# A change to a kernel

A Trainium2 kernel in Tile. Each change is traced through the code before it is run; then its result is given, and at the end why.

## The kernel

This version passes the check below. Parts that the changes do not touch are left out, as marked.

~~~python
from contextlib import ExitStack
import numpy as np
import concourse.bass as bass
import concourse.tile as tile
from concourse import mybir
F32 = mybir.dt.float32
F16 = mybir.dt.float16
BF16 = mybir.dt.bfloat16
F8 = mybir.dt.float8e5
I32 = mybir.dt.int32
U32 = mybir.dt.uint32
AF = mybir.ActivationFunctionType
# ... lines 13 to 15 left out
B, C, H, W = 4, 96, 64, 64
L = H * W
DI, NS, R, KG = 192, 16, 6, 4
D2 = DI - 128
T = 1024
NT = L // T
CH = 512
NCH = L // CH
NR = CH // W
PW = W + 2
# ... lines 26 to 33 left out
def prepare(x, **w):
# ... lines 35 to 73 left out
    dtw = np.concatenate([w["L0_conv_dt_w"], w["L0_conv_dt_b"][:, :, None]], axis=2)
# ... lines 75 to 110 left out
    cen = (np.eye(DI) - 1.0 / DI).astype(f)
# ... lines 112 to 119 left out
    yy, xx = np.divmod(np.arange(L).reshape(32, 128).T, W)
    ki, kj = np.divmod(np.arange(9), 3)
# ... lines 122 to 137 left out
class Step:
    def __init__(self, work, wait=0.0, holds=0, new=False, takes="", frees=""):
        self.work, self.wait, self.holds, self.new = work, wait, holds, new
        self.takes, self.frees = takes.split(), frees.split()
def cost(pe=0.0, dve=0.0, act=0.0, pool=0.0, **more):
    return Step((pe, dve, act, pool), **more)
def wait(us=0.0, **more):
    return Step((0.0,) * 4, us, **more)
NOTHING = wait()
BLOCKED = object()
PE, DVE, ACT, POOL = range(4)
# ... lines 149 to 152 left out
class Clock:
    def __init__(self):
        self.ends = [0.0] * 4
        self.own = 0.0
# ... lines 157 to 159 left out
    def now(self):
        return max(self.ends[DVE], self.due) if self.own is None else self.own
    def unit(self, scanned):
        self.due += PACE
        self.idle, self.beside = max(scanned, self.due), 0.0
    def has_room(self, work, ready):
        now = self.now()
        idle = self.idle if self.own is None else self.own
        if self.own is None and work[DVE] and self.beside >= BESIDE:
            return False
        first = next((e for e in (PE, ACT, DVE, POOL) if work[e]), None)
        if ready > (now if first is None else max(self.ends[first], idle)):
            return False
        return all(not w or e <= now + a for w, e, a in zip(work, self.ends, AHEAD))
    def precede(self, work):
        if self.enter and work[DVE] and self.own is None and self.entered + MARGIN <= self.ends[DVE]:
            self.enter()
    def add(self, engine, us, ready):
        self.ends[engine] = max(self.ends[engine], ready) + us
        return self.ends[engine]
    def queue(self, step, ready):
        end = ready
        for engine in (PE, ACT):
            if step.work[engine]:
                end = self.add(engine, step.work[engine], end)
        ends = [end]
        for engine in (DVE, POOL):
            if step.work[engine]:
                ends.append(self.add(engine, step.work[engine], end))
        self.beside += step.work[DVE]
        return max(ends) + step.wait
class Chain:
    def __init__(self, steps, ready):
# ... lines 193 to 199 stand in the diff
    while True:
        if more and len(active) < width:
            steps = next(chains, None)
            if steps is None:
                more = False
            else:
                active.append(Chain(steps, clock.now()))
                continue
        if not active:
            break
# ... lines 210 to 216 stand in the diff
            if clock.has_room(known.get((chain.kind, chain.done), (1.0,) * 4), chain.ready):
                break
        else:
            yield BLOCKED
            continue
        for tag in chain.takes:
            free[tag] -= 1
        clock.precede(known.get((chain.kind, chain.done), (0.0,) * 4))
        step = next(chain.steps, None)
        if step is None:
            net.hold(-chain.holds)
            active.remove(chain)
            end = max(end, chain.ready)
            continue
        for tag in step.frees:
            free[tag] += 1
        known[chain.kind, chain.done] = step.work
        chain.ready = clock.queue(step, chain.ready)
        chain.done += 1
        net.hold(step.holds - chain.holds)
        chain.holds, chain.new, chain.takes = step.holds, step.new, step.takes
        yield None
    yield wait(max(0.0, end - clock.now()))
class Stream:
    def __init__(self, net, work):
        self.net, self.work, self.ready, self.over, self.piped = net, work, 0.0, False, False
        self.held = 0
    def step(self):
        net = self.net
        net.stream = self
# ... lines 247 to 251 left out
        if step is False:
            self.over = True
            return False
        self.piped = step is None or step is BLOCKED
        if isinstance(step, Step):
            self.ready = net.clock.queue(step, net.clock.now())
        return step is not BLOCKED
class Net:
    def __init__(self, ctx, tc, ins):
        self.tc, self.nc, self.ins = tc, tc.nc, ins
        nc = self.nc
        self.const = ctx.enter_context(tc.tile_pool(name="const", bufs=1))
        self.dram = ctx.enter_context(tc.tile_pool(name="scratch", bufs=1, space=DRAM))
        self.psum = ctx.enter_context(tc.tile_pool(name="mm", bufs=3, space=PSUM))
        for name in ("vecs", "ident", "cen96", "grp3", "add4"):
            setattr(self, name, self.load(name, self.const))
        self.to_row = {}
        for n in (C, DI):
# ... lines 270 to 276 left out
        self.exp_and_log()
# ... lines 278 to 281 left out
    def load(self, name, pool, tag=None):
        src = self.ins[name]
        t = pool.tile(list(src.shape), F32, name="w_" + name, tag=tag or "w_" + name)
        self.nc.sync.dma_start(t, src)
        return t
    def vec(self, col, n=128, p0=0):
        return self.vecs[p0 : p0 + n, col : col + 1]
    def mm(self, name, p=128):
        own = self.own_banks and self.stream is self.streams[0]
        return (self.own_banks if own else self.psum).tile([128, CH], F32, name=name, tag="mm")[:p]
    def has_bank(self):
        if self.own_banks:
            return self.stream.held < (5 if self.stream is self.streams[0] else 3)
# ... lines 295 to 297 left out
    def exp_and_log(self):
        self.nc.scalar.preload_act_table_set("natural_log_exp_and_others")
    def in_program_order(self):
        last = {}
        why = mybir.DependencyInfo(mybir.DependencyClass.NoSync, mybir.DependencyReason.DATA)
        for ins in list(self.nc.cur_bb.bb.instructions):
            if not ins.is_executable:
                continue
            if ins.engine in last:
                self.tc.add_manual_dep(ins, last[ins.engine], why, reason="program order")
            last[ins.engine] = ins.name
    def inv_sqrt_steps(self, out, var, tmp, p):
        nc, eps = self.nc, self.eps[:p]
        nc.scalar.activation(out, var, AF.Ln, bias=eps)
        nc.scalar.activation(out, out, AF.Exp, scale=-0.5)
        nc.scalar.activation(tmp, out, AF.Square)
        yield cost(act=1.9)
# ... lines 315 to 317 left out
        yield cost(dve=2.2)
    def inv_sqrt(self, out, var, tmp, p):
        for _ in self.inv_sqrt_steps(out, var, tmp, p):
# ... lines 321 to 330 left out
        yield cost(dve=0.4)
# ... lines 332 to 334 left out
        yield cost(pe=0.3)
# ... lines 336 to 341 left out
        yield cost(dve=1.6)
# ... lines 343 to 345 left out
        yield cost(pe=0.3)
# ... lines 347 to 349 left out
    def centred(self, x, cen, dst, key, pool, bias=None):
        nc = self.nc
        var = self.mm(f"lnv{key}")
        self.hold(1)
        sqs = {}
        def chain(j):
            yield wait(new=True, takes="sq")
            cs = slice(j * CH, (j + 1) * CH)
            pc = self.mm(f"lnc{key}_{j}")
            nc.tensor.matmul(pc, lhsT=cen, rhs=x[:, cs], start=True, stop=True)
            pc = pc[:C]
            sq = sqs[j] = pool.tile([C, CH], F32, name=f"lnq{key}_{j}", tag="lnq", bufs=4)
            d, view = dst(j)
            if bias is None:
                nc.scalar.activation(sq, pc, AF.Square)
                nc.scalar.copy(d, view(pc))
            else:
                nc.scalar.activation(sq, pc, AF.Square, bias=bias)
                nc.scalar.activation(d, view(pc), AF.Identity, bias=bias)
            yield cost(pe=1.1, act=1.2, frees=f"v{j // 4}")
        def sums(r):
            yield wait(takes=f"v{r}")
# ... lines 372 to 379 left out
            yield cost(pe=1.3, frees="sq sq sq sq")
        def chains():
            for r in range(2):
                for q in range(4):
                    yield chain(4 * r + q)
                yield sums(r)
        yield from pipe(self, chains(), 5, every=-99, sq=4, v0=-3, v1=-3)
# ... lines 387 to 390 left out
    def spread(self, rstd, j, n, key):
        pb = self.mm(f"lnb{key}_{j}")
# ... lines 393 to 397 left out
class Unit:
    def __init__(self, b, k, step, g, i, q):
# ... lines 400 to 407 left out
        self.ts = slice(self.j * T, (self.j + 1) * T)
        self.bc = self.du = None
    def along(self, t):
        return t[:, ::-1] if self.back else t
class Layer0:
    def __init__(self, ctx, net, x1):
        self.net, self.x1 = net, x1
        tc, nc, ins = net.tc, net.nc, net.ins
        wp = ctx.enter_context(tc.tile_pool(name="l0w", bufs=1))
        for name in ("fold", "al", "ds"):
            setattr(self, name, net.load(name, wp))
# ... lines 419 to 425 left out
        self.wc_d = net.dram.tile([C, 9, 256], F32, name="wc_d")
        self.rep = wp.tile([128, 4, 128], BF16, name="rep16")
        self.minus = wp.tile([128, 128], BF16, name="minus")
        nc.vector.tensor_scalar_mul(self.minus, net.ident, -1.0)
        with tc.tile_pool(name="l0prep", bufs=1) as tp:
            nc.vector.tensor_copy(self.rep, net.load("rep", tp))
            w_in = net.load("w_in", tp)
            cw = tp.tile([C, 9, 256], F32, name="cwr")
            nc.sync.dma_start(cw, ins["cw"].partition_broadcast(C))
            nc.vector.tensor_mul(cw, cw, w_in[:, :256].unsqueeze(1).to_broadcast([C, 9, 256]))
            nc.sync.dma_start(self.wc_d, cw)
        dram = net.dram
        self.u_d = [dram.tile([DI, L], F32, name=f"u{b}") for b in range(B)]
        self.z_d = [dram.tile([DI, L], F32, name=f"z{b}") for b in range(B)]
        self.de_d = [dram.tile([KG, DI, L], F32, name=f"de{b}") for b in range(B)]
        self.du_d = [dram.tile([KG, 3, DI, L], BF16, name=f"du{b}") for b in range(B)]
        self.bc_d = [dram.tile([KG, 2 * NS, L], F32, name=f"bcd{b}") for b in range(B)]
        self.y_d = [dram.tile([KG, DI, L], F32, name=f"y{b}") for b in range(B)]
        self.sp = ctx.enter_context(tc.tile_pool(name="l0s", bufs=2))
        self.banks = ctx.enter_context(ExitStack())
        self.ps = self.banks.enter_context(tc.tile_pool(name="l0q", bufs=1, space=PSUM))
# ... lines 447 to 452 stand in the diff
        with tc.tile_pool(name=f"l0u{b}", bufs=1) as up:
            us = []
            yield from self.inputs(b, up, us)
            with tc.tile_pool(name=f"l0b{b}", bufs=1) as sm:
                xp_a, xp_c = (net.load(q, sm) for q in ("xp_a", "xp_c"))
                dtw = net.load("dtw", sm)
# ... lines 459 to 488 stand in the diff
                nc.gpsimd.memset(edge, 0.0)
            yield wait(4.0)
            stats = []
            yield from net.group_norm_stats(x, sm, f"0_{b}", stats)
            mean, rstd = stats
            cen = sm.tile([C, 128], F32, name=f"cen{b}", tag="cen", bufs=1)
            nc.vector.tensor_scalar_mul(cen, net.cen96, rstd)
            yield cost(dve=0.3)
            net.hold(1)
            pb = net.mm(f"cb{b}")
            nc.tensor.matmul(pb[:, 0:1], lhsT=cen, rhs=mean, start=True, stop=True)
            bias = sm.tile([C, 1], F32, name=f"cenb{b}", tag="cenb", bufs=1)
            nc.scalar.mul(bias, pb[:C, 0:1], -1.0)
            net.hold(-1)
            yield cost(pe=0.3, act=0.3)
            yield from net.centred(x, cen, lambda j: (rows(pad, j), as_rows), f"0_{b}", sm, bias)
            rs = net.rstd
            def chain(j):
                pb = net.spread(rs, 32 * (j % 4) + j // 4, C, f"0_{b}")
                yield cost(pe=1.2, holds=1)
                r = rows(pad, j)
                nc.vector.tensor_mul(r, r, as_rows(pb))
                yield cost(dve=0.7)
# ... lines 512 to 575 stand in the diff
            px = net.mm(f"px{b}_{q}_{j}")
            nc.tensor.matmul(px, lhsT=xp_a[:, q, :], rhs=ua, start=True, stop=False)
            yield cost(pe=1.3, holds=1)
# ... lines 579 to 586 stand in the diff
    def steps(self, b, ks, j, us, dtw, sm, xdbl):
        net = self.net
        nc = net.nc
        cs = slice(j * CH, (j + 1) * CH)
        tk = f"{b}_{j}_" + "".join(str(k) for k in ks)
        both = len(ks) == 2
        def tile_of(name, bufs):
            return sm.tile([128, CH], F32, name=f"{name}{tk}", tag=name, bufs=bufs)
        yield wait(new=True, takes="ex lw")
        pd = net.mm(f"pd{tk}")
        for k in ks:
            q = k % 2
            o, m = (pd[64 * q : 64 * q + 64], slice(128, DI)) if both else (pd, slice(0, 128))
            nc.tensor.matmul(o, lhsT=dtw[:, k, m], rhs=xdbl[q, j], start=True, stop=True)
        ex = tile_of("ex", 3)
        nc.scalar.activation(ex, pd, AF.Abs)
        nc.scalar.activation(ex, ex, AF.Exp, scale=-1.0)
        lw, w1 = tile_of("lw", 1), tile_of("w1", 1)
        nc.scalar.activation(lw, ex, AF.Ln, bias=net.one)
        nc.scalar.activation(w1, ex, AF.Identity, bias=net.one)
        yield cost(pe=2.2 if both else 1.1, act=2.7, holds=1, takes="rl")
        rl = tile_of("rl", 2)
        nc.vector.scalar_tensor_tensor(w1, w1, -1.0, ex, ALU.add, ALU.subtract)
        yield cost(dve=0.7, holds=1)
        nc.gpsimd.tensor_sub(lw, lw, w1)
# ... lines 612 to 618 stand in the diff
                us[1][:, j * NR : (j + 1) * NR, :],
            )
        else:
            nc.vector.tensor_mul(ex, rl, us[2 if both else 0][:, cs])
        parts = ((0, 64, ks[0], 128), (64, 128, ks[1], 128)) if both else ((0, 128, ks[0], 0),)
        for p0, p1, k, c0 in parts:
            nc.sync.dma_start(self.de_d[b][k][c0 : c0 + p1 - p0, cs], rl[p0:p1])
        yield cost(dve=0.7, takes="du", frees="rl")
        du = sm.tile([128, 3, CH], BF16, name=f"du{tk}", tag="du", bufs=2)
        nc.scalar.copy(du[:, 0, :], ex)
        yield cost(act=0.6, new=True)
        pr = net.mm(f"pr{tk}")
        nc.tensor.matmul(pr, lhsT=net.ident, rhs=ex, start=True, stop=False)
        nc.tensor.matmul(pr, lhsT=self.minus, rhs=du[:, 0, :], start=False, stop=True)
        nc.scalar.copy(du[:, 1, :], pr)
        yield cost(pe=1.5, act=0.6, holds=1, frees="ex")
        nc.tensor.matmul(
            pr, lhsT=self.minus, rhs=du[:, 1, :], start=False, stop=True, skip_group_check=True
        )
        nc.scalar.copy(du[:, 2, :], pr)
        yield cost(pe=0.4, act=0.6)
        for p0, p1, k, c0 in parts:
            dst = self.du_d[b][k][:, c0 : c0 + p1 - p0, cs]
            nc.sync.dma_start(dst.rearrange("s c t -> c s t"), du[p0:p1])
        self.ready.update((b, k, both, j) for k in ks)
        yield wait(frees="du")
    def scan(self):
# ... lines 646 to 652 stand in the diff
            for q in range(2)
        ]
        ahead = 5
        loaded = 0
        clock = self.net.clock
        def at(m):
            return units[m] if 0 <= m < len(units) else None
        def made(u):
            return all(
                (u.b, u.k, both, 2 * u.j + h) in self.ready for both in (False, True) for h in range(2)
            )
        for n in range(len(units) + 7):
            for m in range(loaded, min(n + ahead + 1, len(units))):
                while not made(units[m]):
                    yield False
            if n == 0:
                while loaded < ahead:
                    self.fetch(units[loaded], units[loaded - 1] if loaded else None)
                    loaded += 1
                self.decay(at(0))
                self.decay(at(1))
# ... lines 674 to 676 left out
            for period, tick, load in ((24, 12, self.fetch_step), (8, 2, self.fetch_block)):
                u = at(n - n % period + period)
                if n % period == tick and u is not None and made(u):
                    load(u)
            for stage, m in ((self.inflow, n + 1), (self.decay, n + 2)):
                if at(m) is not None:
                    stage(at(m))
            if n % 2 == 1 and at(n - 5) is not None:
# ... lines 685 to 688 left out
            if at(n) is not None:
                self.recur(at(n), at(n - 6).summed if n >= 6 else 0.0)
            if at(n - 2) is not None:
                self.weigh(at(n - 2))
            if n % 2 == 0 and at(n - 6) is not None and at(n - 6).i == 3:
                self.settle(at(n - 6))
            if n % 2 == 1 and at(n - 7) is not None and at(n - 7).i == 3:
                self.store(at(n - 7))
            clock.unit(self.scanned[1])
            self.next = at(n + 1)
            if self.next is not None:
# ... lines 700 to 703 left out
    def fetch(self, u, before):
        sp, nc = self.sp, self.net.nc
        b, k, j, g, ts = u.b, u.k, u.j, u.g, u.ts
        c0 = 64 * g
        halves = [slice(j * T + h * CH, j * T + (h + 1) * CH) for h in range(2)]
        if not u.first_of_step:
            u.bc = before.bc
        elif u.bc is None:
            self.fetch_step(u)
        if u.first_of_step and u.step == 0:
            u.state = sp.tile([128, DI // D8], F32, name=f"st{u.key}", tag="st")
        else:
            u.state = before.state
        if not u.first_of_block:
            u.du, u.sums = before.du, before.sums
        else:
            u.sums = {"add": None}
            if u.du is None:
                self.fetch_block(u)
        if u.i == 1 and u.s == 1 and (k == 0 or u.back):
            add = u.sums["add"] = sp.tile([128, CH], F32, name=f"ad{u.key}", tag="ad", bufs=1)
            src = self.y_d[b][k - 2] if u.back else self.u_d[b]
            for h in range(2):
                nc.scalar.dma_start(add[64 * h : 64 * h + 64], src[c0 : c0 + 64, halves[h]])
        self.net.clock.add(ACT, 0.6, self.scanned[1])
        u.da = sp.tile([128, T], F32, name=f"da{u.key}", tag="da", bufs=6)
        src = self.de_d[b][k][c0 + D8 * u.s : c0 + D8 * u.s + D8, ts]
# ... lines 731 to 736 left out
    def fetch_block(self, u):
        u.du = []
        for q in range(2):
            t = self.sp.tile([96, T], BF16, name=f"du{u.key}_{q}", tag=f"du{q}")
            c0 = 64 * u.g + 32 * q
            self.net.nc.sync.dma_start(t, self.du_d[u.b][u.k][:, c0 : c0 + 32, u.ts])
            u.du.append(t)
    def decay(self, u):
        u.decayed = self.net.clock.add(ACT, 1.15, 0.0)
        a = u.k * (DI // D8) + u.n
        self.net.nc.scalar.activation(u.da, u.da, AF.Exp, scale=self.al[:, a : a + 1])
    def inflow(self, u):
        u.spread = self.net.clock.add(PE, 0.8, self.scanned[1])
# ... lines 750 to 764 left out
    def recur(self, u, free):
        nc, clock = self.net.nc, self.net.clock
        self.scanned = (self.scanned[1], clock.add(DVE, 2.33, max(u.decayed, free)))
        u.hh = self.sp.tile([128, T], F32, name=f"hh{u.key}", tag="hh", bufs=6)
        first = 0.0 if u.step == 0 else u.state[:, u.n : u.n + 1]
# ... lines 770 to 778 left out
    def total(self, u, v):
# ... lines 780 to 782 left out
        if u.i == 0:
            py = u.sums["py"] = self.ps.tile([128, CH], F32, name=f"py{u.key}", tag="py")
            if u.sums["add"] is not None:
                m = self.net.ident if u.back else self.skip[:, u.g, :]
                for q in range(4):
                    qs = slice(32 * q, 32 * q + 32)
                    nc.tensor.matmul(py[qs], lhsT=m[:, qs], rhs=u.sums["add"], start=True, stop=False)
        py = u.sums["py"]
# ... lines 791 to 804 left out
    def store(self, u):
        yb = u.sums["yb"]
        c0 = 64 * u.g
# ... lines 808 to 812 left out
    def behind(self, b):
        net = self.net
        tc, nc, ins = net.tc, net.nc, net.ins
        HB = 2
        while not all((b, 3, j) in self.summed for j in range(NT)):
            yield BLOCKED
        with (
            tc.tile_pool(name=f"l0o{b}", bufs=1, side="right") as big,
            tc.tile_pool(name=f"l0c{b}", bufs=2, side="right") as op,
        ):
            cen_a, cen_c, wo_a, wo_c = (net.load(q, big) for q in ("cen_a", "cen_c", "wo_a", "wo_c"))
            for j0 in range(NCH - HB, -1, -HB):
                if j0 % (NCH // 2) == NCH // 2 - HB:
# ... lines 826 to 832 left out
                    yield wait(4.0)
# ... lines 834 to 840 left out
                def centred(i):
                    j = j0 + i
                    cs = slice(j * CH, (j + 1) * CH)
# ... lines 844 to 848 left out
                    yield wait(5.0)
# ... lines 850 to 853 left out
                    for g, (o, c0, n) in enumerate(((ca, 0, 128), (cc, 128, D2))):
                        pc = net.mm(f"pc{g}{b}_{j}")
# ... lines 856 to 859 left out
                        pc = pc[:n]
# ... lines 861 to 877 left out
                def gated(i):
                    j = j0 + i
                    cs = slice(j * CH, (j + 1) * CH)
# ... lines 881 to 909 left out
class Layer1:
    def __init__(self, ctx, net, x1, x2):
        self.net, self.x1, self.x2 = net, x1, x2
# ... lines 913 to 915 left out
    def cleared(self):
        tc, nc = self.net.tc, self.net.nc
        with tc.tile_pool(name="l1z", bufs=1, side="right") as zp:
# ... lines 919 to 921 left out
            for v in self.views:
                for lo in (0, GW - 2):
                    nc.sync.dma_start(v[lo : lo + 2].rearrange("y x d -> x y d"), zero)
                    yield wait(6.0)
                    nc.sync.dma_start(v[:, lo : lo + 2], zero)
                    yield wait(6.0)
    def image(self, b):
        tc = self.net.tc
        with tc.tile_pool(name=f"l1i{b}", bufs=1, side="right") as ix:
# ... lines 931 to 936 left out
    def before(self, b, idx, wt):
        net = self.net
        tc, nc = net.tc, net.nc
        with tc.tile_pool(name=f"l1o{b}", bufs=1, side="right") as keep:
            om = keep.tile([128, 32, 27], F32, name=f"om{b}", tag="om")
            yield from self.offsets(b, om)
            yield from self.positions(b, om, idx, wt)
    def offsets(self, b, om):
        net = self.net
        tc, nc = net.tc, net.nc
        with tc.tile_pool(name=f"l1a{b}", bufs=1, side="right") as pre:
# ... lines 948 to 950 left out
            pad = pre.tile([C, PW, PW], F32, name=f"pad1_{b}", tag="pad")
            for edge in (pad[:, 0, :], pad[:, PW - 1, :], pad[:, :, 0], pad[:, :, PW - 1]):
                nc.gpsimd.memset(edge, 0.0)
            yield wait(4.0)
# ... lines 955 to 960 left out
            def filled(j):
                cs = slice(j * CH, (j + 1) * CH)
# ... lines 963 to 971 left out
            def chunk(j):
                r0 = j * NR
                po = net.mm(f"po{b}_{j}")
                for k in range(9):
                    dy, dx = divmod(k, 3)
# ... lines 977 to 1003 left out
                for q in range(4):
                    dy, dx = divmod(q, 2)
# ... lines 1006 to 1009 left out
                yield wait(frees="pix")
            yield from pipe(self.net, (chunk(j) for j in range(NCH)), 3, oc=1, pix=2)
    def positions(self, b, om, idx, wt):
        net = self.net
        tc, nc = net.tc, net.nc
        with tc.tile_pool(name=f"l1p{b}", bufs=1, side="right") as pre:
            base = net.load("base", pre)
            yield wait(4.0)
# ... lines 1018 to 1056 left out
    def sample(self, b, idx, wt):
        net = self.net
        tc, nc = net.tc, net.nc
        with tc.tile_pool(name=f"l1g{b}", bufs=1, side="right") as gp:
# ... lines 1061 to 1063 left out
            def taps(t, k0):
                yield wait(takes="g")
                key = f"{b}_{t}_{k0}"
                j, q = divmod(t, 2)
                cs = slice(j * 256, (j + 1) * 256)
                g = gp.tile([128, 3, 4 * C], F32, name=f"g{key}", tag="g", bufs=6)
                for k in range(3):
# ... lines 1071 to 1077 left out
                    yield cost(pool=1.5, wait=7.0 * (k == 2))
# ... lines 1079 to 1086 left out
                if added:
                    weights = wt[:, 9 * t + k0 : 9 * t + k0 + 3, :].unsqueeze(3).to_broadcast([128, 3, 4, C])
# ... lines 1089 to 1092 left out
                first = q == 0 and k0 == 0
# ... lines 1094 to 1125 left out
                yield wait(frees="xo")
            chains = (taps(t, k0) for t in range(4 * NCH) for k0 in (0, 3, 6))
            yield from pipe(self.net, chains, 8, g=6, st=1, xo=1)
class Fourier:
    def __init__(self, ctx, net):
        tc, nc, ins = net.tc, net.nc, net.ins
        self.net = net
        wp = ctx.enter_context(tc.tile_pool(name="l2w", bufs=1))
# ... lines 1134 to 1139 left out
        self.rows = wp.tile([128, DI], F32, name="rows")
# ... lines 1141 to 1145 left out
    def prepare(self, tp):
        net = self.net
        nc, ins = net.nc, net.ins
# ... lines 1149 to 1154 left out
        yield wait(6.0)
# ... lines 1156 to 1164 left out
        yield cost(dve=1.6)
# ... lines 1166 to 1171 left out
        yield cost(dve=1.6)
    def one_matrix(self, d, matrix, key):
        nc = self.net.nc
        def chain(c0):
            pt = self.net.mm(f"f{key}_{c0}").rearrange("p (c j) -> p c j", j=64)
            for c in range(8):
                for part in range(2):
                    nc.tensor.matmul(
                        pt[64 * part : 64 * part + 64, c, :],
                        lhsT=d[:, :, c0 + c],
                        rhs=matrix[:, 64 * part : 64 * part + 64],
                        start=True,
                        stop=True,
                    )
                if c == 3:
                    yield cost(pe=1.1, holds=1)
            nc.scalar.copy(d[:, :, c0 : c0 + 8], pt.rearrange("p c j -> p j c"))
            yield cost(pe=1.1, act=0.7)
        yield from pipe(self.net, (chain(c0) for c0 in range(0, C, 8)), 2)
    def run(self, b, t):
        net = self.net
        tc, nc = net.tc, net.nc
        with tc.tile_pool(name=f"l2b{b}", bufs=1) as big:
            tl = big.tile([C + 1, L], F32, name=f"tl{b}", tag="tl")
            nc.gpsimd.memset(tl[C:], 1.0)
            with tc.tile_pool(name=f"l2n{b}", bufs=2) as pool:
                yield from normed(net, t, tl, f"2_{b}", pool)
            tv = tl.rearrange("c (n1 n2) -> c n1 n2", n2=64)
            with tc.tile_pool(name=f"l2s{b}", bufs=2) as pool:
                for g in range(2):
                    yield from self.half(f"{b}_{g}", g, tv, t, pool, pool)
    def half(self, key, g, tv, t, pool, big):
        net = self.net
# ... lines 1205 to 1207 left out
        rows = self.rows[:, ch].unsqueeze(1).to_broadcast([128, 4, C])
        def hidden(m):
# ... lines 1210 to 1221 left out
            if m == 0:
                for p in (0, 64):
                    first = d[p : p + 1, 0, :]
                    nc.vector.tensor_add(first, first, self.rbib[p : p + 1, ch])
            yield cost(dve=0.6)
        yield from pipe(self.net, (hidden(m) for m in range(0, 64, 4)), 3)
        yield from self.one_matrix(d, self.dft1, f"1_{key}")
        def second(k):
            m2 = pool.tile([128, 4, 128], F32, name=f"m2{key}_{k}", tag="m2", bufs=4)
            nc.sync.dma_start(m2, net.ins["dft2"][:, k : k + 4, :])
            yield wait(5.0, new=True)
# ... lines 1233 to 1237 left out
        yield from pipe(self.net, (second(k) for k in range(0, 64, 4)), 4)
        yield from self.one_matrix(d, self.idft1, f"2_{key}")
        to = t.rearrange("c (n1 n2) -> c n2 n1", n2=64)
        def last(m):
            m2 = pool.tile([128, 8, 64], F32, name=f"i2{key}_{m}", tag="m2", bufs=4)
            nc.sync.dma_start(m2, net.ins["idft2"][:, m : m + 8, :])
            yield wait(5.0, new=True, takes="yt")
# ... lines 1245 to 1255 left out
        yield from pipe(self.net, (last(m) for m in range(0, 64, 8)), 4, yt=1)
def normed(net, t, tl, key, pool):
# ... lines 1258 to 1261 left out
    def chain(j):
        cs = slice(j * CH, (j + 1) * CH)
        pb = net.spread(rs, 32 * (j % 4) + j // 4, C, key)
        yield cost(pe=1.2, holds=1)
        net.nc.vector.tensor_mul(tl[:C, cs], tl[:C, cs], pb)
        yield cost(dve=0.7)
    yield from pipe(net, (chain(j) for j in range(NCH)), 3)
class Ffn:
    def __init__(self, ctx, net, n, b1, b2):
        nc, tc = net.nc, net.tc
        self.net, self.n = net, n
        wp = ctx.enter_context(tc.tile_pool(name=f"f{n}w", bufs=1))
# ... lines 1274 to 1278 left out
        self.bias = wp.tile([128, 4], F32, name=f"bias{n}")
        nc.vector.tensor_copy(self.bias, q)
    def prepare(self, tp):
        net, n = self.net, self.n
        w1, w2 = net.load(f"f{n}w1", tp), net.load(f"f{n}w2", tp)
        yield wait(6.0)
        net.nc.gpsimd.tensor_copy(self.w1, w1, saturate=False)
        net.nc.gpsimd.tensor_copy(self.w2, w2, saturate=False)
        yield cost(pool=1.5)
    def run(self, b, t):
        net, n = self.net, self.n
        tc, nc = net.tc, net.nc
        with tc.tile_pool(name=f"fb{n}_{b}", bufs=1) as big, tc.tile_pool(name=f"fs{n}_{b}", bufs=2) as pool:
            tl = big.tile([C, L], F32, name=f"fl{n}_{b}", tag="tl")
            yield from normed(net, t, tl, f"f{n}_{b}", pool)
            def chunk(j):
                yield wait(takes="xq")
                cs = slice(j * CH, (j + 1) * CH)
# ... lines 1297 to 1310 left out
                if net.own_banks:
                    for g in range(3):
                        bias = self.bias[:, g : g + 1]
                        nc.vector.tensor_scalar(h16[:, g], h16[:, g], bias, 0.0, ALU.add, ALU.max)
                    yield cost(dve=1.5, takes="h8")
                else:
                    for g in range(3):
                        nc.scalar.activation(h16[:, g], h16[:, g], AF.Relu, bias=self.bias[:, g : g + 1])
                    yield cost(act=2.1, takes="h8")
                h8 = pool.tile([128, 3, CH], F8, name=f"h8{key}", tag="h8")
                if net.own_banks:
                    nc.vector.tensor_copy(h8, h16, saturate=False)
                    yield cost(dve=1.0, new=True, takes="o16", frees="h16")
                else:
                    nc.gpsimd.tensor_copy(h8, h16, saturate=False)
                    yield cost(pool=1.5, new=True, takes="o16", frees="h16")
                po = net.mm(f"po{key}")
# ... lines 1328 to 1331 left out
                if net.own_banks:
                    yield cost(pe=1.3, act=0.6, frees="h8")
                    nc.vector.tensor_scalar_add(o16, o16, self.bias[:C, 3:4])
                else:
                    nc.scalar.activation(o16, o16, AF.Identity, bias=self.bias[:C, 3:4])
                    yield cost(pe=1.3, act=1.3, frees="h8")
                nc.vector.tensor_add(t[:, cs], t[:, cs], o16)
                yield cost(dve=1.0, frees="o16")
            yield from pipe(self.net, (chunk(j) for j in range(NCH)), 4, xq=2, h16=2, h8=2, o16=2)
class LinearAttention:
    def __init__(self, ctx, net):
        self.net = net
        wp = ctx.enter_context(net.tc.tile_pool(name="l3w", bufs=1))
        self.wkv, self.wqT, self.wff, self.heads = (net.load(q, wp) for q in ("wkv", "wqT", "wff", "heads"))
    def run(self, b, t):
        net = self.net
        tc, nc = net.tc, net.nc
        with tc.tile_pool(name=f"l3b{b}", bufs=1) as big, tc.tile_pool(name=f"l3s{b}", bufs=2) as pool:
            tl = big.tile([C + 1, L], F32, name=f"tl3{b}", tag="tl")
# ... lines 1351 to 1353 left out
            pa = net.mm(f"pa{b}", C)[:, :C]
            def keys_and_values(m):
                pk = net.mm(f"pk{b}_{m}")[:, : 2 * C].rearrange("p (s c) -> p s c", c=C)
# ... lines 1357 to 1362 left out
            yield from pipe(self.net, (keys_and_values(m) for m in range(32)), 3)
# ... lines 1364 to 1367 left out
            p1 = net.mm(f"p1{b}", C)[:, :128]
# ... lines 1369 to 1372 left out
            p2 = net.mm(f"p2{b}", C + 1)[:, :128]
# ... lines 1374 to 1377 left out
            def chunk(j):
                cs = slice(j * CH, (j + 1) * CH)
                po = net.mm(f"p3{b}_{j}")
                nc.tensor.matmul(po, lhsT=m2, rhs=tl[:, cs], start=True, stop=True)
                yield cost(pe=1.0, holds=1)
                nc.vector.scalar_tensor_tensor(t[:, cs], po[:C], net.vec(V_BFF, C), t[:, cs], ALU.add, ALU.add)
                yield cost(dve=0.8)
            yield from pipe(self.net, (chunk(j) for j in range(NCH)), 3)
class Layers23:
    def __init__(self, ctx, net, x2, out):
        self.net, self.x2, self.out = net, x2, out
# ... lines 1389 to 1392 left out
    def prepare(self):
        with self.net.tc.tile_pool(name="l23t", bufs=1) as tp:
            for layer in (self.ffn2, self.ffn3, self.fourier):
                yield from layer.prepare(tp)
    def image(self, b):
        net = self.net
        while b not in self.net.sampled:
            yield BLOCKED
        with net.tc.tile_pool(name=f"t{b}", bufs=1) as tp:
            t = tp.tile([C, L], F32, name=f"t{b}", tag="t")
            net.nc.sync.dma_start(t, self.x2[b])
            yield wait(4.0)
            yield from self.fourier.run(b, t)
            yield from self.ffn2.run(b, t)
            yield from self.attn.run(b, t)
            yield from self.ffn3.run(b, t)
            yield NOTHING
            net.nc.sync.dma_start(self.out[b], t)
def layer0(net, x1):
    net.x1 = x1
def layer1(net, x1, x2):
    net.x2 = x2
def layers23(net, x2, out):
    with ExitStack() as ctx:
# ... lines 1417 to 1423 stand in the diff
            yield from l0.before(2)
            yield from l0.before(3)
# ... lines 1426 to 1431 stand in the diff
                yield from l1.image(b)
        streams = net.streams = [Stream(net, ends()), Stream(net, middle())]
        clock = net.clock
        def go():
            return any([stream.step() for stream in (streams if net.sampling_last else streams[::-1])])
        def alone():
            if clock.own is None:
                clock.own = max(clock.ends)
            if not go():
                clock.own += 0.5
        for goes in l0.scan():
            if not goes:
                alone()
                continue
            if clock.own is not None:
                clock.due = max(clock.due, clock.own + PACE)
                clock.idle = max(clock.idle, clock.due)
                clock.own = None
            while go():
                pass
        l0.banks.close()
        net.own_banks = ctx.enter_context(net.tc.tile_pool(name="own", bufs=5, space=PSUM))
        while not all(stream.over for stream in streams):
            alone()
        net.in_program_order()
def kernel(**inputs):
    import concourse.bacc as bacc
    from concourse.bass_utils import run_bass_kernel_spmd
    arrays = {f"in_{n}": v for n, v in prepare(**{n: np.asarray(v) for n, v in inputs.items()}).items()}
    nc = bacc.Bacc("TRN2", target_bir_lowering=False, num_devices=1)
    ins = {
        n[3:]: nc.dram_tensor(n, v.shape, mybir.dt.from_np(v.dtype), kind="ExternalInput").ap()
        for n, v in arrays.items()
    }
    out = nc.dram_tensor("out_0", (B, C, L), F32, kind="ExternalOutput").ap()
    with tile.TileContext(nc) as tc, ExitStack() as ctx:
        net = Net(ctx, tc, ins)
        between = ctx.enter_context(tc.tile_pool(name="between", bufs=1, space=DRAM))
# ... lines 1470 to 1475 left out
    return r.results[0]["out_0"].reshape(B, C, H, W)
~~~

## The check

Each version is built for the chip and then run in the instruction-level simulator with its race detector on. The run must end, and the outputs must be finite and agree with the reference within bounds. A version can fail by a data race, a semaphore race, a deadlock, NaN or inf, wrong values, a read of memory that it has not written, or a refusal by the build. The simulator fills memory that was never written with NaN and refuses most reads of bytes that still belong to an earlier tile. Tile gives a tile its slot at its first write; tiles of one tag take their slots in the order in which the code first writes them, while other ready work may be reordered; a deadlock over slots is found when the kernel is built. The race detector takes semaphore waits and drains, with what follows from them, as order. Queue order serves between TensorE's matmuls and transposes, except in the row-tile case below; on another engine it does not order a compute instruction's write after an earlier compute instruction's read, whatever the distance. It also counts as data races, when nothing orders them, two engines on one PSUM bank and 32-partition quadrant, reads included; two matmuls from different row tiles of one tiling mode into one bank and quadrant; and two Pool instructions in which different Q7 cores both read or both write the same 16 partitions, the cores being counted from each operand's start partition. A wait on an engine's compute instruction covers its earlier compute instructions. Most reads of SBUF or PSUM bytes last written under another tensor's name are refused, padding included.

## Change 1, to the kernel above

~~~diff
--- before.py
+++ after.py
@@ -193,7 +193,7 @@
         self.steps, self.ready = steps, ready
         self.done, self.holds, self.new, self.takes = 0, 0, True, []
         self.kind = steps.gi_code
-def pipe(net, chains, width, every=0, **tiles):
+def pipe(net, chains, width, every=0, lane=None, **tiles):
     chains, active = iter(chains), []
     clock, known, more = net.clock, net.known, True
     end, free = clock.now(), tiles
@@ -210,7 +210,11 @@
         for n, chain in enumerate(active):
             if chain.new and not net.has_bank():
                 continue
-            if any(a.done <= chain.done + every for a in active[:n]):
+            if any(
+                a.done <= chain.done + every
+                for a in active[:n]
+                if lane is None or (a.kind is lane) == (chain.kind is lane)
+            ):
                 continue
             if not all(free[tag] > 0 for tag in chain.takes):
                 continue
@@ -447,6 +451,39 @@
         self.ready, self.summed = set(), set()
         self.scanned = (0.0, 0.0)
         self.settled = 0.0
+    def first(self):
+        net = self.net
+        tc, nc = net.tc, net.nc
+        b = 0
+        with tc.tile_pool(name=f"l0u{b}", bufs=1) as up, tc.tile_pool(name=f"l0b{b}", bufs=1) as sm:
+            us = []
+            x = self.tokens(b, up, us)
+            xp_a, xp_c = (net.load(q, sm) for q in ("xp_a", "xp_c"))
+            dtw = net.load("dtw", sm)
+            xdbl = {}
+            with tc.tile_pool(name=f"l0a{b}", bufs=1) as big, tc.tile_pool(name=f"l0i{b}", bufs=1) as cp:
+                pad = big.tile([C, PW, PW], F32, name=f"pad{b}", tag="pad")
+                weights = self.conv_weights(b, cp)
+                yield from self.normed_rows(b, x, pad)
+                def rows_first():
+                    yield self.conv(b, 0, pad, us, weights, cp)
+                    for j in range(NCH):
+                        if j + 1 < NCH:
+                            yield self.conv(b, j + 1, pad, us, weights, cp)
+                        yield self.projected(b, j, us, xp_a, xp_c, sm, xdbl, (0,), f"c{j}")
+                        for ks in ((0,), (0, 2), (2,)):
+                            yield self.steps(b, ks, j, us, dtw, sm, xdbl)
+                tokens = {f"c{j}": 0 for j in range(NCH)}
+                yield from pipe(
+                    net, rows_first(), 6, every=2, lane=Layer0.conv.__code__,
+                    ex=3, lw=1, rl=2, du=2, zt=1, **tokens,
+                )
+            def columns():
+                for j in range(NCH):
+                    yield self.projected(b, j, us, xp_a, xp_c, sm, xdbl, (1,))
+                    for ks in ((1,), (1, 3), (3,)):
+                        yield self.steps(b, ks, j, us, dtw, sm, xdbl)
+            yield from pipe(net, columns(), 5, every=2, ex=3, lw=1, rl=2, du=2)
     def before(self, b):
         net = self.net
         tc, nc, ins = net.tc, net.nc, net.ins
@@ -459,30 +496,41 @@
                 yield wait(4.0)
                 xdbl = {}
                 def chains():
-                    yield self.projected(b, 0, us, xp_a, xp_c, sm, xdbl)
+                    yield self.projected(b, 0, us, xp_a, xp_c, sm, xdbl, (1, 0))
                     for j in range(NCH):
                         for ks in ((1,), (0, 1), (3,), (2, 3), (0,), (2,)):
                             yield self.steps(b, ks, j, us, dtw, sm, xdbl)
                         if j + 1 < NCH:
-                            yield self.projected(b, j + 1, us, xp_a, xp_c, sm, xdbl)
+                            yield self.projected(b, j + 1, us, xp_a, xp_c, sm, xdbl, (1, 0))
                 yield from pipe(self.net, chains(), 5, every=2, ex=3, lw=1, rl=2, du=2)
-    def inputs(self, b, up, us):
-        tc, nc, ins = self.net.tc, self.net.nc, self.net.ins
+    @staticmethod
+    def rows(pad, j):
+        return pad[:, 1 + j * NR : 1 + (j + 1) * NR, 1 : 1 + W]
+    @staticmethod
+    def as_rows(t):
+        return t.rearrange("p (h w) -> p h w", w=W)
+    def tokens(self, b, up, us):
         xa = up.tile([128, L], F32, name=f"xa{b}", tag="xa")
         xc = up.tile([128, L], F32, name=f"xc{b}", tag="xc")
         us += [xa, xa.rearrange("p (h w) -> p w h", w=W), xc]
         x = xa[:C]
-        nc.sync.dma_start(x, ins["x"][b])
-        def rows(pad, j):
-            return pad[:, 1 + j * NR : 1 + (j + 1) * NR, 1 : 1 + W]
-        def as_rows(t):
-            return t.rearrange("p (h w) -> p h w", w=W)
+        self.net.nc.sync.dma_start(x, self.net.ins["x"][b])
+        return x
+    def inputs(self, b, up, us):
+        tc = self.net.tc
+        x = self.tokens(b, up, us)
         with tc.tile_pool(name=f"l0a{b}", bufs=1) as big:
             pad = big.tile([C, PW, PW], F32, name=f"pad{b}", tag="pad")
-            yield from self.normed_rows(b, x, pad, rows, as_rows)
-            yield from self.convolved(b, pad, xa, xc, rows, as_rows)
-    def normed_rows(self, b, x, pad, rows, as_rows):
-        net = self.net
+            yield from self.normed_rows(b, x, pad)
+            with tc.tile_pool(name=f"l0i{b}", bufs=1) as sm:
+                weights = self.conv_weights(b, sm)
+                yield wait(4.0)
+                yield from pipe(
+                    self.net, (self.conv(b, j, pad, us, weights, sm) for j in range(NCH)), 2,
+                    zt=1, **{f"c{j}": 0 for j in range(NCH)},
+                )
+    def normed_rows(self, b, x, pad):
+        net, rows, as_rows = self.net, self.rows, self.as_rows
         tc, nc = net.tc, net.nc
         with tc.tile_pool(name=f"l0n{b}", bufs=2) as sm:
             for edge in (pad[:, 0, :], pad[:, PW - 1, :], pad[:, :, 0], pad[:, :, PW - 1]):
@@ -512,64 +560,67 @@
                 nc.scalar.activation(r, r, AF.Identity, scale=net.vec(V_ING, C), bias=net.vec(V_INB, C))
                 yield cost(act=0.8)
             yield from pipe(self.net, (chain(j) for j in range(NCH)), 3)
-    def convolved(self, b, pad, xa, xc, rows, as_rows):
-        net = self.net
-        tc, nc, ins = net.tc, net.nc, net.ins
-        with tc.tile_pool(name=f"l0i{b}", bufs=1) as sm:
-            wc = sm.tile([C, 9, 256], F32, name=f"wc{b}", tag="wc")
-            nc.sync.dma_start(wc, self.wc_d)
-            wz = sm.tile([C, 256], F32, name=f"wz{b}", tag="wz")
-            nc.sync.dma_start(wz, ins["w_in"][:, 256:])
-            yield wait(4.0)
-            xct_v = xc.rearrange("p (w h) -> p h w", h=H)
-            def chain(j):
-                cs = slice(j * CH, (j + 1) * CH)
-                r0 = j * NR
-                for g in range(2):
-                    pp = net.mm(f"pc{g}_{b}_{j}")
-                    for q in range(9):
-                        dy, dx = divmod(q, 3)
-                        nc.tensor.matmul(
-                            pp,
-                            lhsT=wc[:, q, g * 128 : (g + 1) * 128],
-                            rhs=pad[:, r0 + dy : r0 + dy + NR, dx : dx + W],
-                            start=(q == 0),
-                            stop=(q == 8),
-                        )
-                        if q < 8:
-                            yield cost(pe=0.8, holds=1)
-                    if g == 0:
-                        nc.scalar.activation(xa[:, cs], pp, AF.Silu, bias=net.vec(V_CBA))
-                    else:
-                        nc.scalar.activation(xc[:64, cs], pp[:64], AF.Silu, bias=net.vec(V_CBC, 64))
-                        nc.scalar.activation(
-                            xct_v[64:, r0 : r0 + NR, :],
-                            as_rows(pp[64:]),
-                            AF.Silu,
-                            bias=net.vec(V_CBC, 64, 64),
-                        )
-                    net.exp_and_log()
-                    yield cost(pe=0.8, act=4.0, new=True, takes="zt" if g else "")
-                zts = []
-                for g, (c0, n) in enumerate(((0, 128), (128, D2))):
-                    pz = net.mm(f"pz{g}_{b}_{j}")
-                    nc.tensor.matmul(pz, lhsT=wz[:, c0 : c0 + 128], rhs=rows(pad, j), start=True, stop=True)
-                    zt = sm.tile([128, CH], F32, name=f"zt{g}_{b}_{j}", tag=f"zt{g}")
-                    nc.scalar.activation(zt[:n], pz[:n], AF.Silu)
-                    zts.append((c0, n, zt))
-                net.exp_and_log()
-                yield cost(pe=2.0, act=3.8)
-                for c0, n, zt in zts:
-                    nc.sync.dma_start(self.z_d[b][c0 : c0 + n, cs], zt[:n])
-                nc.sync.dma_start(self.u_d[b][:128, cs], xa[:, cs])
-                nc.sync.dma_start(self.u_d[b][128:, cs], xc[:64, cs])
-                yield wait(frees="zt")
-            yield from pipe(self.net, (chain(j) for j in range(NCH)), 2, zt=1)
-    def projected(self, b, j, us, xp_a, xp_c, sm, xdbl):
+    def conv_weights(self, b, sm):
+        nc = self.net.nc
+        wc = sm.tile([C, 9, 256], F32, name=f"wc{b}", tag="wc")
+        nc.sync.dma_start(wc, self.wc_d)
+        wz = sm.tile([C, 256], F32, name=f"wz{b}", tag="wz")
+        nc.sync.dma_start(wz, self.net.ins["w_in"][:, 256:])
+        return wc, wz
+    def conv(self, b, j, pad, us, weights, sm):
+        net, rows, as_rows = self.net, self.rows, self.as_rows
+        nc = net.nc
+        wc, wz = weights
+        xa, _, xc = us
+        xct_v = xc.rearrange("p (w h) -> p h w", h=H)
+        cs = slice(j * CH, (j + 1) * CH)
+        r0 = j * NR
+        for g in range(2):
+            pp = net.mm(f"pc{g}_{b}_{j}")
+            for q in range(9):
+                dy, dx = divmod(q, 3)
+                nc.tensor.matmul(
+                    pp,
+                    lhsT=wc[:, q, g * 128 : (g + 1) * 128],
+                    rhs=pad[:, r0 + dy : r0 + dy + NR, dx : dx + W],
+                    start=(q == 0),
+                    stop=(q == 8),
+                )
+                if q < 8:
+                    yield cost(pe=0.8, holds=1)
+            if g == 0:
+                nc.scalar.activation(xa[:, cs], pp, AF.Silu, bias=net.vec(V_CBA))
+            else:
+                nc.scalar.activation(xc[:64, cs], pp[:64], AF.Silu, bias=net.vec(V_CBC, 64))
+                nc.scalar.activation(
+                    xct_v[64:, r0 : r0 + NR, :],
+                    as_rows(pp[64:]),
+                    AF.Silu,
+                    bias=net.vec(V_CBC, 64, 64),
+                )
+            net.exp_and_log()
+            yield cost(pe=0.8, act=4.0, new=True, takes="zt" if g else "")
+        zts = []
+        for g, (c0, n) in enumerate(((0, 128), (128, D2))):
+            pz = net.mm(f"pz{g}_{b}_{j}")
+            nc.tensor.matmul(pz, lhsT=wz[:, c0 : c0 + 128], rhs=rows(pad, j), start=True, stop=True)
+            zt = sm.tile([128, CH], F32, name=f"zt{g}_{b}_{j}", tag=f"zt{g}")
+            nc.scalar.activation(zt[:n], pz[:n], AF.Silu)
+            zts.append((c0, n, zt))
+        net.exp_and_log()
+        yield cost(pe=2.0, act=3.8)
+        for c0, n, zt in zts:
+            nc.sync.dma_start(self.z_d[b][c0 : c0 + n, cs], zt[:n])
+        nc.sync.dma_start(self.u_d[b][:128, cs], xa[:, cs])
+        nc.sync.dma_start(self.u_d[b][128:, cs], xc[:64, cs])
+        yield wait(frees=f"zt c{j}")
+    def projected(self, b, j, us, xp_a, xp_c, sm, xdbl, qs, takes=""):
         net = self.net
         nc = net.nc
         cs = slice(j * CH, (j + 1) * CH)
-        for q in (1, 0):
+        if takes:
+            yield wait(new=True, takes=takes)
+        for q in qs:
             xd = sm.tile([NX, CH], F32, name=f"xd{b}_{q}_{j}", tag=f"xd{q}")
             hp = slice(64 * q, 64 * q + 64)
             ua = us[0][:, cs] if q == 0 else us[1][:, j * NR : (j + 1) * NR, :]
@@ -579,8 +630,8 @@
             nc.tensor.matmul(px, lhsT=xp_c[hp], rhs=us[2][hp, cs], start=False, stop=True)
             nc.scalar.activation(xd, px[:NX], AF.Identity, bias=net.vec(V_X1, NX))
             xdbl[q, j] = xd
-            yield cost(pe=1.3, act=0.7, new=q == 1)
-        for q in (1, 0):
+            yield cost(pe=1.3, act=0.7, new=q == 1 and len(qs) > 1)
+        for q in qs:
             nc.sync.dma_start(self.bc_d[b][q][:, cs], xdbl[q, j][: 2 * NS])
             nc.sync.dma_start(self.bc_d[b][q + 2][:, cs], xdbl[q, j][64 + R + 1 :])
         yield NOTHING
@@ -612,7 +663,17 @@
         yield cost(pool=1.3, holds=1)
         nc.vector.scalar_tensor_tensor(rl, pd, 0.0, lw, ALU.max, ALU.add)
         yield cost(dve=0.7, frees="lw")
-        if not both and ks[0] % 2:
+        if both and ks[0] % 2 == ks[1] % 2:
+            q, xc = ks[0] % 2, us[2]
+            own, far = slice(64 * q, 64 * q + 64), slice(64 - 64 * q, 128 - 64 * q)
+            turned = xc.rearrange("p (a b) -> p b a", a=64)
+            nc.vector.tensor_mul(ex[own], rl[own], xc[own, cs])
+            nc.vector.tensor_mul(
+                ex[far].rearrange("p (a b) -> p a b", b=64),
+                rl[far].rearrange("p (a b) -> p a b", b=64),
+                turned[far, j * NR : (j + 1) * NR, :],
+            )
+        elif not both and ks[0] % 2:
             nc.vector.tensor_mul(
                 ex.rearrange("p (w h) -> p w h", h=H),
                 rl.rearrange("p (w h) -> p w h", h=H),
@@ -646,7 +707,7 @@
         units = [
             Unit(b, k, step, g, i, q)
             for b in range(B)
-            for k in (1, 3, 0, 2)
+            for k in ((1, 3, 0, 2) if b else (0, 1, 3, 2))
             for step in range(NT)
             for g in range(NG)
             for i in range(4)
@@ -1417,7 +1478,7 @@
         l0 = Layer0(ctx, net, net.x1)
         l1 = Layer1(ctx, net, net.x1, x2)
         def ends():
-            yield from l0.before(0)
+            yield from l0.first()
             l23 = Layers23(ctx, net, x2, out)
             yield from l23.prepare()
             yield from l0.before(1)
@@ -1426,6 +1487,8 @@
             for b in range(B):
                 yield from l23.image(b)
         def middle():
+            while not l0.scanned[1]:
+                yield BLOCKED
             yield from l1.cleared()
             for b in range(B):
                 yield from l0.behind(b)
~~~

### Trace

1. Hunks in order.
- `pipe`: new keyword `lane`; the `every` spacing applies only between chains of the same side.
- `Layer0.first`: new, image 0 only. Pools l0u0, l0b0, l0a0, l0i0; chains `conv`, `projected`, `steps` with ks `(0,)`, `(0, 2)`, `(2,)`, then `(1,)`, `(1, 3)`, `(3,)`.
- `before`: `projected` gets `(1, 0)`.
- `inputs`, `tokens`, `rows`, `as_rows`, `normed_rows`: split of the old code.
- `convolved` becomes `conv_weights` and `conv`, with `frees=f"zt c{j}"`.
- `projected`: loops over `qs`, optional `takes`.
- `steps`: new branch for a pair of equal parity, with two VectorE products on partition halves.
- `scan`: unit order `(0, 1, 3, 2)` for b = 0.
- `ends` calls `first`; `middle` yields BLOCKED until `l0.scanned[1]`.

2. `pipe` and tokens. `c0` to `c7` start at 0, and `conv` ends with `yield wait(frees=f"zt c{j}")`. `projected` for j begins with `yield wait(new=True, takes="c0")` for j = 0. Chain order is conv 0, conv 1, projected 0, three `steps`, conv 2, and so on, ending with conv 7 before projected 6, then projected 7. Could projected 0 wait on a conv that is never started? Conv j always precedes projected j in `rows_first`, and width 6 admits both. For j = 7 the guard `if j + 1 < NCH` skips a ninth conv, and c7 was freed by conv 7. In `inputs` the `c{j}` tokens are only freed, and their keys exist. The lane test separates `conv` from the rest, since `kind` is `steps.gi_code` and conv's code object is the one passed. That closes.

3. Data that `projected` reads. For q = 0 it reads `us[0][:, cs]` and `us[2][0:64, cs]`; conv j writes `xa[:, cs]` and `xc[:64, cs]`. For q = 1 it needs `us[1]` and `xc[64:]` across every image row, and `columns()` starts after the first `pipe` has finished, so all eight convs are traced. No unwritten SBUF bytes here.

4. `xd0` has one buffer. Does projected j+1 overwrite it before the `steps` of j are traced? The spacing test demands every earlier chain of the lane to have `done` above `chain.done + 2`. The `steps` matmuls on `xdbl[q, j]` are emitted right after the first yield, so they are in code before projected j+1 gets to start. Closed by `a.done <= chain.done + every`.

5. The new VectorE products for ks = (0, 2): q = 0, `own` = 0:64, `far` = 64:128. `turned[far, j * NR : (j + 1) * NR, :]` views xc[64:] as rows h by columns w. Conv j writes `xct_v[64:, r0 : r0 + NR, :]`, the same image rows; for j = 0 rows 0 to 7, for j = 3 rows 24 to 31, for j = 7 rows 56 to 63. Shapes are 64 × 8 × 64 on each side. Each product's inputs start in one quadrant (0 or 64). For ks = (1, 3), q = 1, own = 64:128 and far = 0:64, where turning xc[:64] gives columns. The product layout thus puts ks[0] and ks[1] on different halves, as `parts` does: `((0, 64, ks[0], 128), (64, 128, ks[1], 128))`. Are rl and ex filled that way?

6. The producer of rl is `pd`. These lines are printed and lie between the hunks at 579 and 612, whose offset is 51 on both, so nothing in between has changed:
`q = k % 2`
`o, m = (pd[64 * q : 64 * q + 64], slice(128, DI)) if both else (pd, slice(0, 128))`
`nc.tensor.matmul(o, lhsT=dtw[:, k, m], rhs=xdbl[q, j], start=True, stop=True)`.
Old pairs (0, 1) and (2, 3) give q = 0 and q = 1, hence pd[0:64] and pd[64:128], the whole tile.

7. With ks = (0, 2) by hand, j = 0: k = 0 gives q = 0, o = pd[0:64]; k = 2 gives q = 0 again, o = pd[0:64]. `start=True` makes the second overwrite the first, as the Trainium skill's page on PSUM describes. Nothing writes pd[64:128]. For (1, 3) both go to pd[64:128] and pd[0:64] stays unwritten. The result is the same for j = 3 and j = 7.

8. Does a later line fill or avoid the missing half? The next is `nc.scalar.activation(ex, pd, AF.Abs)`, where `pd = net.mm(f"pd{tk}")` is [128, CH]: all 128 partitions are read. No memset and no slicing stands between. Later `scalar_tensor_tensor(rl, pd, 0.0, lw, ALU.max, ALU.add)` reads it again.

9. What lies in those bytes? `mm` takes one of the three slots of tag "mm", used before by conv tiles `pc{g}_0_j`, whose matmuls write all 128 partitions (`wc[:, q, g * 128 : (g + 1) * 128]`), among others. Partitions 64 to 127 of the bank then hold bytes last written under another tensor's name, and such a read is refused; were the bank untouched there, it would be never-written memory. Either way the ScalarE read is illegal. Values would be wrong too (k = 0's delta lost), but that comes after the refusal.

10. Remaining places. `scan` with `(0, 1, 3, 2)`: fetch for k = 3 takes `y_d[b][1]` and for k = 2 `y_d[b][0]`, and both forward passes precede their reverses. `middle` is blocked only until the scan's first `recur`; the scan waits on `made(units[m])`, which `first` in `ends` supplies, so nothing circles. Space: l0a0 (66·66·4 = 17424 bytes) and l0i0 now live beside l0b0, but the total cannot be formed with weight shapes left out. Nothing printed shows a refusal by the build.

11. Weighing: the half-written pd is certain on every schedule and met at the first `steps(0, (0, 2), 0, ...)`, before any scan or output. The wrong delta values follow from the same lines, later. The forecast is a refused read of PSUM bytes that the pd tile never wrote.

Verdict before the run: it reads memory that it has not written, or goes out of bounds (chance of passing: 3 in 100).

### Result

The version read memory that it had not written, or went out of bounds.

~~~text
RuntimeError: Attempt to read data for psum tensor pd0_0_02_417 (id: 32) accessed memory that's potentially conflicting with
  - pz1_0_1_385 (line 295, 
~~~

## Trying a fix

Step 7 found it: pd0_0_02 is image 0, chunk 0, ks (0, 2). The conflicting pz1_0_1, z tile 1 of conv 1, is the slot's older owner in step 9; line 295 is its own, and the message is cut there. Halves must follow position in ks, as `parts` does.

~~~diff
--- before.py
+++ after.py
@@ -646,8 +646,7 @@
         yield wait(new=True, takes="ex lw")
         pd = net.mm(f"pd{tk}")
-        for k in ks:
-            q = k % 2
-            o, m = (pd[64 * q : 64 * q + 64], slice(128, DI)) if both else (pd, slice(0, 128))
-            nc.tensor.matmul(o, lhsT=dtw[:, k, m], rhs=xdbl[q, j], start=True, stop=True)
+        for h, k in enumerate(ks):
+            o, m = (pd[64 * h : 64 * h + 64], slice(128, DI)) if both else (pd, slice(0, 128))
+            nc.tensor.matmul(o, lhsT=dtw[:, k, m], rhs=xdbl[k % 2, j], start=True, stop=True)
         ex = tile_of("ex", 3)
         nc.scalar.activation(ex, pd, AF.Abs)
~~~

Pairs (0, 2) and (1, 3) now fill pd[0:64] and pd[64:128], matching `parts` and the own and far products; (0, 1) and (2, 3) keep their halves. No tile or instruction is added, and the build already reached the simulator. The remaining risk is a later fault hidden so far, in the token order, the new scan order or left-out lines; the printed code shows none. Chance of passing: 88 in 100.

The patched version passed the check.

The run confirms that placing each half by its position in `ks` is enough for the check, on values as well as on reads; the patched version was not run on a chip. It cures the fault and gives up no overlap and no part of the change. Two references in the try are loose. Step 9 names "conv tiles `pc{g}_0_j`" "among others", not the z tile. By the hunk offsets, line 295 of the changed file is the `tile` call in `mm`, which makes the pd tiles as well as the z tile.

## Why change 1 failed

The rule is the checker's, borne out by the message: most reads of bytes last written under another tensor's name are refused. In the kernel before the change, the pairs `(0, 1)` and `(2, 3)` protected these lines, since parity and position in `ks` agreed there.

A chip would be harmed (not run): for (0, 2), k = 0's delta for channels 128 to 191 is overwritten by k = 2's. The other half takes stale PSUM data, since neither matmul writes it; per the Trainium skill's PSUM page a `first_mm` matmul clears only bits, not data, and only over the quadrants that it writes.

The trace in hindsight. The forecast was right, and steps 6 to 8 decided it. Step 9 left the earlier owner open; the message shows a z tile of conv 1, also written over 128 partitions, and rules out the alternative of never-written bytes. Step 4 words the spacing test too widely: it covers only the earlier chains of the lane still in `active`. A chain that has left `active` is not tested, but all of its code is already emitted, so the step's conclusion stands. Step 10 formed no space total, because weight shapes are left out; the build of the patched version was not refused. The lost delta that step 9 expected goes with the same repair, and the run showed no second fault.

To carry over. When a change feeds a helper new index pairs, recompute each destination slice derived from the index (here `k % 2`) and confirm that the writes do not overwrite one another and together cover every partition that a later read touches.
